# A change to a kernel

A Trainium2 kernel in raw Bass. Each change is traced through the code before it is run; then its result is given, and at the end why.

## The kernel

This version passes the check below. Parts that the changes do not touch are left out, as marked.

~~~python
import numpy as np
import concourse.bass as bass
from concourse import mybir
from contextlib import ExitStack
P = 128
F32 = mybir.dt.float32
ALU = mybir.AluOpType
ACT = mybir.ActivationFunctionType
# ... lines 9 to 14 stand in the diff
    if isinstance(value, int) and value <= 0:
        return
    eng.wait_ge(sem, value)
def slots(eng, n, lag, body):
    for s in range(lag):
        body(s)
    with eng.Fori(lag, n) as s:
        body(s)
    for s in range(n, n + lag):
        body(s)
# ... lines 25 to 27 left out
def inside(i, n):
    return not isinstance(i, int) or 0 <= i < n
def build(nc, x, W_in, W_z, conv_w, conv_b, dt_bias, A_log, D_param, norm_pre_w, norm_gated_w, W_out,
          w_router, w1, b1, w2, b2, c_in, wmod, consts, out):
    NB, T, D = x.shape
    NC = T // P
    NT = NB * NC
    NX = norm_gated_w.shape[0] // P
    DI = NX * P
    NH = A_log.shape[0]
    HD = DI // NH
    NBLK = NX + 2
    KC = conv_w.shape[1]
    NE, _, HID = w1.shape
    NK = HID // P
# ... lines 43 to 58 stand in the diff
            return ctx.enter_context(nc.sbuf_tensor(name, shape, dt))
        def pb(name, shape, dt=F32):
            return ctx.enter_context(nc.psum_tensor(name, shape, dt))
# ... lines 62 to 71 stand in the diff
        cst = sb("cst", [P, C["all"].stop])
        ident, triS, triI = cst[:, 0:P], cst[:, P:2 * P], cst[:, 2 * P:3 * P]
        ropeC, ropeS = cst[:, 3 * P:3 * P + T], cst[:, 3 * P + T:3 * P + 2 * T]
        ones = sb("ones", [P, P])
        eps = sb("eps", [P, 1])
        rows = sb("rows", [64, P])
# ... lines 78 to 88 left out
        wr_sb = sb("wr_sb", [P, NE])
        b2B = sb("b2B", [P, NE, P])
# ... lines 91 to 110 left out
        big = sb("big", [P, 8, T])
# ... lines 112 to 119 left out
        cth = [sb("cth_a", [P, T])[:, :], sb("cth_b", [P, T])[:, :]]
        rhsL = [big[:, 4, :], big[:, 5, :]]
        E4 = [big[:, 6, :], big[:, 7, :]]
        M4 = [sb("M4a", [P, NH * P]), sb("M4b", [P, NH * P])]
        xB = sb("xB", [P, NC, DI + P])
# ... lines 125 to 142 left out
        ms = sb("ms", [P, 2, 1])
# ... lines 144 to 177 stand in the diff
        xtT = yz[:, 0, :].rearrange("p (i d) -> p i d", i=2)
# ... lines 179 to 185 stand in the diff
        s_gd, s_gm, s_ge = sem("gate_diag"), sem("gate_mm"), sem("gate_evac")
# ... lines 187 to 200 left out
        b_sd, b_S, b_Y, b_yo, b_yd, b_ys, b_yz, b_ss = (sem("b_sdec"), sem("b_state"), sem("b_Y"), sem("b_yo"), sem("b_yd"),
# ... lines 202 to 225 stand in the diff
        CONV0, CONV1, CONV_T, CONV2 = -7, -6, -5, -4
# ... lines 227 to 249 left out
        def tiles(eng, stage):
            for u in range(-RING, RING):
                stage(u, u % RING)
            with eng.Fori(1, TILES // RING - 1) as j:
                for u in range(RING):
                    stage(RING * j + u, u)
            for t in range(TILES - RING, TILES + RING):
                stage(t, t % RING)
        def tile(t, u, lag):
# ... lines 259 to 265 stand in the diff
            return ap.unsqueeze(2).broadcast_to([P, NH, n])
# ... lines 267 to 271 left out
        def _(sp):
# ... lines 273 to 284 left out
            def fetch(b, par):
                wait(sp, b_z, NC * (b - 1))
                wait(sp, b_O, NC * (b - 1))
                for i, src in enumerate((hT, qT)):
                    sp.dma_start(hq[:, par, i, :], tokens(src, b)).then_inc(s_hq[par], 16)
# ... lines 290 to 294 left out
            sp.wait_ge(s_md, 16)
# ... lines 296 to 312 stand in the diff
                for k in range(TOPK):
                    sp.dma_start(res[:, b, k, :, :], res_d[k * NTOK + b * T:k * NTOK + (b + 1) * T, :].rearrange(
                        "(c p) d -> p c d", p=P)).then_inc(f_ld[b], 16)
            with sp.Fori(0, NB) as b:
                sp.wait_ge(f_x, b + 1)
                sp.dma_start(out[bass.ds(b, 1), :, :].rearrange("b (c p) d -> p (b c) d", p=P),
                             x_sb[:, bass.ds(b, 1), :, :].rearrange("p b c d -> p (b c) d")).then_inc(d_st, 16)
            sp.wait_ge(d_st, 16 * NB)
        @block.scalar
        def _(act):
# ... lines 323 to 335 left out
            nc.scalar.activation(negA[:, :], hb[:, NH:2 * NH], ACT.Exp).then_inc(s_pra, 1)
            for b in range(NB):
                act.wait_ge(s_gm, b + 1)
                for k in range(NX):
                    nc.scalar.activation(woB[:, b, k, :], bank[g_bank[b % 2]][:, k * P:(k + 1) * P],
                                         ACT.Copy, scale=cols[:, R_NG + k:R_NG + k + 1])
# ... lines 342 to 350 stand in the diff
            act.wait_ge(s_rl2, 1)
            nc.scalar.activation(rstd[:, :], lnv[:, :], ACT.Exp, scale=-0.5).then_inc(s_rs, 1)
# ... lines 353 to 380 left out
            def slot(b, par, c):
# ... lines 382 to 415 left out
                if i := at(b, par, c, -1):
                    k, _, _, cc = i
                    wait(act, b_L, k - 1)
                    for h in range(NH):
                        ins = nc.scalar.activation(rhsL[cc % 2][:, h * P:(h + 1) * P], triI, ACT.Copy,
                                                   scale=dtA[:, bass.ds(k, 1), h])
# ... lines 422 to 436 left out
            act.wait_ge(s_stc, 2)
# ... lines 438 to 459 stand in the diff
                    n, v = i
                    act.wait_ge(e_T, n + 1)
                    wait(act, e_h, n - 1)
                    nc.scalar.activation(xtT[:, v % 2, :], bank[2 + v % 2][:, 0:P], ACT.Copy).then_inc(e_Te, 1)
                if i := tile(t, u, 0):
                    t, u = i
                    act.wait_ge(e_h, t + 1)
                    wait(act, e_o, t - 1)
                    for k in range(NK):
                        ins = nc.scalar.activation(gT[:, u % 2, k * P:(k + 1) * P], bank[u % 2][:, k * P:(k + 1) * P],
# ... lines 470 to 480 stand in the diff
            nc.gpsimd.memset(eps[:, :], EPS).then_inc(s_one, 1)
# ... lines 482 to 491 left out
            def slot(b, par, c):
# ... lines 493 to 522 left out
                if i := at(b, par, c, LAG_T):
# ... lines 524 to 530 left out
                    nc.gpsimd.tensor_tensor(rg[:, q, :], ms[:, q, :], nhalf[:, :], ALU.pow).then_inc(b_rg, 1)
                if i := at(b, par, c, LAG_Y):
                    k, _, _, cc = i
                    pool.wait_ge(b_yd, k + 1)
# ... lines 535 to 561 stand in the diff
# ... lines 562 to 602 left out
# ... lines 603 to 610 stand in the diff
            ins.then_inc(s_gd, 1)
            def stats(b):
                for c in range(NC):
                    ins = nc.vector.bn_stats(st6[:, bass.ds(NC * b + c, 1), :].rearrange("p a m -> p (a m)"),
                                             x_sb[:, bass.ds(b, 1), c, :].rearrange("p b d -> p (b d)"))
                ins.then_inc(s_st, 1)
# ... lines 617 to 634 left out
            def normalise(b, xh):
                for c in range(NC):
                    ins = nc.vector.tensor_scalar(xh[:, c * P:(c + 1) * P],
                                                  x_sb[:, bass.ds(b, 1), c, :].rearrange("p b d -> p (b d)"),
                                                  mv[:, 0, bass.ds(NC * b + c, 1)],
                                                  rstd[:, bass.ds(NC * b + c, 1)], ALU.subtract, ALU.mult)
                return ins
# ... lines 642 to 667 left out
            def link(ins):
                chain[0] += 1
                ins.then_inc(s_link, 1)
                dve.wait_ge(s_link, chain[0])
# ... lines 672 to 757 left out
# ... lines 758 to 872 stand in the diff
                    n, v = i
                    e = dve.value_load(t_exp[0:1, bass.ds(n, 1)], min_val=0, max_val=NE - 1)
                    wait(dve, e_h, n - 1)
                    nc.vector.tensor_copy(w1c[:, v % 2, :], w1_sb[:, bass.ds(e, 1), :].rearrange("p e h -> p (e h)"))
# ... lines 877 to 900 stand in the diff
                nc.vector.tensor_tensor(x_sb[:, b, :, :], x_sb[:, b, :, :], r1, ALU.add).then_inc(f_x, 1)
        @block.tensor
        def _(pe):
            pe.wait_ge(s_cst, 16 * 6)
            nc.tensor.transpose(bank[0][:, 0:NR], rows[0:NR, :], ident[0:NR, 0:NR]).then_inc(s_pre, 1)
# ... lines 906 to 913 left out
            for j in range(6):
                mm = nc.tensor.matmul(bank[1][:, 64 + j * NB:64 + (j + 1) * NB], wmod_sb[:, j * P:(j + 1) * P], siluc[:, 1, :],
# ... lines 916 to 963 left out
            def slot(b, par, c):
# ... lines 965 to 1023 left out
                if i := at(b, par, c, LAG_O):
# ... lines 1025 to 1029 left out
                    for i in range(NX):
                        nc.tensor.matmul(bank[6][:, 2 * P:3 * P], ynT[:, cc % 2, i * P:(i + 1) * P],
                                         woB[:, bass.ds(kb, 1), i, :].rearrange("p b d -> p (b d)"),
                                         start=(i == 0), stop=(i == NX - 1))
# ... lines 1034 to 1066 stand in the diff
                    n, v = i
                    pe.wait_ge(e_ld[v], 16 * (nth(n, v, RING) + 1))
                    wait(pe, e_Te, n - 1)
                    nc.tensor.transpose(bank[2 + v % 2][:, 0:P], xt[:, v, 0:P], ident).then_inc(e_T, 1)
                if i := tile(t, u, 0):
# ... lines 1072 to 1075 left out
                    for k in range(NK):
                        mm = nc.tensor.matmul(bank[v % 2][:, k * P:(k + 1) * P], w1c[:, v % 2, k * P:(k + 1) * P], xtT[:, v % 2, :],
                                              start=True, stop=True)
                    mm.then_inc(e_h, 1)
                if i := tile(t, u, 1):
# ... lines 1081 to 1083 left out
                    for k in range(NK):
                        mm = nc.tensor.matmul(bank[4 + v % 2][:, 0:P], gT[:, v % 2, k * P:(k + 1) * P],
                                              w2c[:, v % 4, k * P:(k + 1) * P], start=(k == 0), stop=(k == NK - 1))
                    mm.then_inc(e_o, 1)
# ... lines 1088 to 1090 left out
NAMES = {"x": "L0_attn_x", "W_in": "L0_attn_W_in", "W_z": "L0_attn_W_zxbcdt", "conv_w": "L0_attn_conv_w",
         "conv_b": "L0_attn_conv_b", "dt_bias": "L0_attn_dt_bias", "A_log": "L0_attn_A_log", "D_param": "L0_attn_D_param",
# ... lines 1093 to 1128 stand in the diff
    from concourse.bass_utils import run_bass_kernel_spmd
# ... lines 1130 to 1137 left out
~~~

## The check

Each version is built for the chip and then run in the instruction-level simulator with its race detector on. The run must end, and the outputs must be finite and agree with the reference within bounds. A version can fail by a data race, a semaphore race, a deadlock, NaN or inf, wrong values, a read of memory that it has not written, or a refusal by the build. The simulator fills memory that was never written with NaN and refuses most reads of bytes that still belong to an earlier tile.

## Change 1, to the kernel above

~~~diff
--- before.py
+++ after.py
@@ -9,6 +9,7 @@
 AX = mybir.AxisListType.X
 EPS = 1e-5
 BIG = 1.0e30
+WHOLE = 8388608.0
 TOPK = 2
 I32, U32 = mybir.dt.int32, mybir.dt.uint32
 def wait(eng, sem, value):
@@ -43,16 +44,11 @@
     ZB, XB0, DT0 = 0, DI, DI + NBLK * P
     assert D == P and T == 512
     NTOK = NB * T
-    REG = NTOK + P
     RING = 8
-    TILES = -(-(TOPK * NTOK // P + NE - 1) // RING) * RING
-    NDUM = RING
-    RW = P + 2
-    RID, RWT = P, P + 1
-    assert TILES - TOPK * NTOK // P <= NDUM
-    C = layout(NB, NC, NE, TILES, NDUM)
-    rows_d = nc.dram_tensor("dispatched_rows", [NE * REG + NDUM * P, RW], F32, kind="Internal").ap()
-    res_d = nc.dram_tensor("expert_results", [TOPK * NTOK + (NE + NDUM) * P, P], F32, kind="Internal").ap()
+    TILES = -(-(TOPK * NT + NE - 1) // RING) * RING
+    C = layout(NB, NC, NE, TILES)
+    h2_d = nc.dram_tensor("second_layernorm_rows", [NTOK, P], F32, kind="Internal").ap()
+    res_d = nc.dram_tensor("expert_results", [TOPK * NTOK + TILES * P, P], F32, kind="Internal").ap()
     mod_d = nc.dram_tensor("modulation_rows", [2, NB, P], F32, kind="Internal").ap()
     with ExitStack() as ctx:
         def sb(name, shape, dt=F32):
@@ -62,10 +58,9 @@
         def sem(name):
             return ctx.enter_context(nc.semaphore(name))
         x_sb = sb("x_sb", [P, NB, NC, P])
-        hold = sb("hold", [P, NB * TOPK * NC * RW])
+        hold = sb("hold", [P, 2 * NB * T])
         qT = hold[:, 0:NB * T].rearrange("p (b t) -> p b t", b=NB)
         hT = hold[:, NB * T:2 * NB * T].rearrange("p (b t) -> p b t", b=NB)
-        xrow = hold[:, :].rearrange("p (b k c r) -> p b k c r", k=TOPK, c=NC, r=RW)
         res = hold[:, 0:2 * NB * T].rearrange("p (b k c d) -> p b k c d", k=TOPK, c=NC, d=P)
         w1_sb = sb("w1_sb", [P, NE, HID])
         w2_sb = sb("w2_sb", [P, NE, NK, P])
@@ -144,34 +139,38 @@
         rg = sb("rg", [P, 2, 1])
         nhalf = sb("nhalf", [P, 1])
         xo = sb("xo", [P, P])
-        xh2, xm, h2T = (big[:, 2 * i:2 * i + 2, :].rearrange("p b t -> p (b t)") for i in range(3))
-        NG = 2 * NC
+        xh2 = [big[:, 2 * i:2 * i + 2, :].rearrange("p b t -> p (b t)") for i in range(2)]
+        xm = [big[:, 4 + 2 * i:6 + 2 * i, :].rearrange("p b t -> p (b t)") for i in range(2)]
+        h2T = M4
         shB, scB = (xbcT[:, 0, 2 * i:2 * i + 2, :].rearrange("p k (a d) -> p (k a) d", d=P) for i in range(2))
-        lg = sb("lg", [P, NG, NE])
-        eq = sb("eq", [P, NG, NE])
-        rest = sb("rest", [P, NG, NE])
-        oh = sb("oh", [P, TOPK, NG, NE])
-        top = sb("top", [P, TOPK, NG])
-        pick = sb("pick", [P, TOPK, NG])
-        ex = sb("ex", [P, NG, NE + 1])
-        zsum = sb("zsum", [P, 2, NG])
-        chosen = sb("chosen", [P, NG, NE])
-        before = sb("before", [P, NG + 1, NE])
-        place = sb("place", [P, NG, NE])
-        where = sb("where", [P, TOPK, NG, NE])
-        posf = sb("posf", [P, TOPK, NG])
-        pos = sb("pos", [P, NB // 2, TOPK * NG], U32)
-        tick = sb("tick", [P, 1])
+        NP = 2 * NC
+        NA = NT * NE
+        def routed(i, n=1):
+            return hold[:, i * NA:(i + n) * NA].rearrange("p (a e) -> p a e", e=NE)
+        lg, eq, rest, chosen, place = (routed(i) for i in range(5))
+        oh, where = (hold[:, i * NA:(i + 2) * NA].rearrange("p (k a e) -> p k a e", k=TOPK, e=NE) for i in (5, 7))
+        scan = [routed(9), routed(10), hold[:, 11 * NA:12 * NA + NE].rearrange("p (a e) -> p a e", e=NE)]
+        ex = hold[:, 13 * NA:14 * NA + NT].rearrange("p (a e) -> p a e", e=NE + 1)
+        cells = hold[:, 15 * NA:15 * NA + TILES * NE]
+        isplace = hold[:, 18 * NA:18 * NA + 16 * P].rearrange("p (i d) -> p i d", d=P)
+        istile = hold[:, 26 * NA:26 * NA + 16 * TILES].rearrange("p (i n) -> p i n", n=TILES)
+        top = sb("top", [P, TOPK, NT])
+        pick = sb("pick", [P, NT])
+        zsum = sb("zsum", [P, NT])
+        wts = sb("wts", [P, TOPK, NT])
+        posf = sb("posf", [P, TOPK * NT])
+        plo = sb("plo", [P, TOPK * NT])
+        phi = sb("phi", [P, TOPK * NT])
         desc = sb("desc", [P, NE])
-        count = sb("count", [P, NE])
-        cmp_ = xB[0:1, 0:2, :].rearrange("p c d -> p (c d)")
-        tiles_e = sb("tiles_e", [1, NE])
-        ends_e = sb("ends_e", [1, NE])
-        tl = cth[0][0:1, 0:4 * TILES].rearrange("p (i n) -> p i n", i=4)
-        t_base = sb("t_base", [1, TILES], I32)
+        tiles_e = sb("tiles_e", [P, NE])
+        ends_e = sb("ends_e", [P, NE])
+        first_e = sb("first_e", [P, NE])
+        E_ = cth[0][:, 0:TILES]
+        tb, tsel = (cth[1][:, i * TILES:(i + 1) * TILES] for i in range(2))
         t_exp = sb("t_exp", [1, TILES], I32)
-        padpos = sb("padpos", [P, NE], U32)
-        xt = sb("xt", [P, RING, RW])
+        src_ix = sb("src_ix", [P, TILES], U32)
+        dst_ix = sb("dst_ix", [P, TILES], U32)
+        xt = sb("xt", [P, RING, P])
         w1c = big[:, 0:2, :]
         w2c = big[:, 2:6, :]
         gT = big[:, 6:8, :]
@@ -179,7 +178,6 @@
         b1c = sb("b1c", [P, 4, NK])
         b2c = M4[0][:, :].rearrange("p (i d) -> p i d", i=4)
         yt = M4[1][:, :].rearrange("p (i d) -> p i d", i=4)
-        idt = [sb(f"idt{i}", [P, 1], U32) for i in range(4)]
         bank = [pb(f"bank{i}", [P, 512]) for i in range(8)]
         s_cst, s_wts, s_x, s_moe = sem("constants_loaded"), sem("weights_loaded"), [sem(f"x_loaded_{b}") for b in range(NB)], sem("moe_weights_loaded")
         s_one, s_pre, s_prd, s_pra = sem("memsets_done"), sem("prep_pe"), sem("prep_dve"), sem("prep_act")
@@ -202,24 +200,20 @@
                                                         sem("b_ysum"), sem("b_yz"), sem("b_ss"))
         b_ms, b_rg, b_yT, b_yTe, b_O, b_xo, b_x2 = (sem("b_ms"), sem("b_rg"), sem("b_yT"), sem("b_yT_evac"), sem("b_out"),
                                                     sem("b_xo"), sem("b_x2"))
-        c_xh, c_T, c_ev, c_lg, c_le = (sem("c_normalised"), sem("c_transposed"), sem("c_columns"), sem("c_logits"),
-                                       sem("c_logits_read"))
         s_link = sem("softplus_link")
         s_mr2 = sem("mod_rows_product")
         s_mr, s_md, s_mb = sem("mod_rows"), sem("mod_rows_stored"), sem("mod_rows_spread")
-        s_dd, s_pd = sem("padding_ids"), sem("padding_tiles_stored")
-        c_row, c_link, c_exi, c_exp, c_cho, c_rk, c_pos = (sem("c_rows"), sem("c_link"), sem("c_exp_in"), sem("c_exp"),
-            sem("c_chosen"), sem("c_ranks"), sem("c_positions"))
-        c_xm, c_bef = sem("c_values"), sem("c_before")
-        c_sc = sem("c_scattered")
-        t_cnt, t_pad, t_tab, t_link, t_psc = (sem("t_counts"), sem("t_pad_ready"), sem("t_table"), sem("t_link"),
-                                              sem("t_padding_scattered"))
+        c_xh, c_sx, c_xm, c_T, c_ev, c_lg, c_h2 = (sem("c_normalised"), sem("c_scaled"), sem("c_shifted"), sem("c_transposed"),
+                                                   sem("c_columns"), sem("c_logits"), sem("c_rows_stored"))
+        c_link, c_exi, c_exp, c_cho, c_scan, c_rk, c_cnt = (sem("c_link"), sem("c_exp_in"), sem("c_exp"), sem("c_chosen"),
+                                                           sem("c_scanned"), sem("c_ranks"), sem("c_counts"))
+        t_pos, t_pl, t_tl, t_mm, t_src, t_tab = (sem("t_positions"), sem("t_isplace"), sem("t_istile"), sem("t_table_product"),
+                                                 sem("t_indices"), sem("t_experts"))
         e_ld = [sem(f"e_loaded_{i}") for i in range(RING)]
-        e_T, e_Te, e_w, e_h, e_g, e_o, e_y, e_id = (sem("e_transposed"), sem("e_columns"), sem("e_weights"), sem("e_hidden"),
-                                                    sem("e_gelu"), sem("e_out"), sem("e_weighted"), sem("e_ids"))
-        e_tk = sem("e_tick")
+        e_T, e_Te, e_w, e_h, e_g, e_o, e_y, e_b = (sem("e_transposed"), sem("e_columns"), sem("e_weights"), sem("e_hidden"),
+                                                    sem("e_gelu"), sem("e_out"), sem("e_result"), sem("e_bias"))
         e_sc = [sem(f"e_scattered_{i}") for i in range(4)]
-        f_ld, f_x, f_link, d_st = [sem(f"f_loaded_{b}") for b in range(NB)], sem("f_x"), sem("f_link"), sem("stored")
+        f_w, f_ld, f_x, f_link, d_st = sem("f_weighted"), [sem(f"f_loaded_{b}") for b in range(NB)], sem("f_x"), sem("f_link"), sem("stored")
         g_bank = (5, 7)
         block = ctx.enter_context(nc.Block())
         LAG_Y, LAG_T, LAG_O = 2, 3, 4
@@ -259,7 +253,6 @@
             return (t - lag, (u - lag) % RING) if inside(t - lag, TILES) else None
         def nth(t, u, ring):
             return t // ring if isinstance(t, int) else (t - u) * (RING // ring) // RING + u // ring
-        LINKS = 18 + NG - 1
         def by_head(ap):
             return ap.rearrange("p (h q) -> p h q", h=NH)
         def per_head(ap, n):
@@ -296,17 +289,10 @@
             sp.wait_ge(b_Y, NC * (NB - 1))
             for i, dst in enumerate((shB, scB)):
                 sp.dma_start(dst, mod_d[i:i + 1, :, :].broadcast_to([P, NB, P])).then_inc(s_mb, 16)
-            sp.wait_ge(t_tab, 1)
-            sp.wait_ge(c_sc, 16 * TOPK * NC * NB)
-            sp.wait_ge(t_psc, 16 * NE)
-            sp.wait_ge(s_pd, 16)
-            def load(t, u):
-                if i := tile(t, u, 0):
-                    t, u = i
-                    base = sp.value_load(t_base[0:1, bass.ds(t, 1)], min_val=0, max_val=NE * REG + (NDUM - 1) * P)
-                    wait(sp, e_y, t - RING + 1)
-                    sp.dma_start(xt[:, u, :], rows_d[bass.ds(base, P), :]).then_inc(e_ld[u], 16)
-            tiles(sp, load)
+            for g in range(NB // 2):
+                sp.wait_ge(c_xm, 2 * g + 2)
+                sp.dma_start(h2_d[g * NP * P:(g + 1) * NP * P, :].rearrange("(n p) d -> p n d", p=P),
+                             xm[g % 2].rearrange("p (n d) -> p n d", d=P)).then_inc(c_h2, 16)
             for i in range(4):
                 sp.wait_ge(e_sc[i], 16 * TILES // 4)
             for b in range(NB):
@@ -342,9 +328,6 @@
                 nc.scalar.activation(gbB[:, b, :], bank[g_bank[b % 2]][:, NX * P:(NX + 1) * P], ACT.Copy).then_inc(s_ge, 1)
             act.wait_ge(s_mr, 1)
             act.dma_start(mod_d.rearrange("i b d -> b i d"), modrow[:, :, :]).then_inc(s_md, 16)
-            act.wait_ge(s_dd, 1)
-            act.dma_start(rows_d[NE * REG:NE * REG + NDUM * P, :].rearrange("(n p) r -> p n r", p=P), xt[:, :, :]
-                          ).then_inc(s_pd, 16)
             act.wait_ge(s_one, 1)
             act.wait_ge(s_stc, 1)
             nc.scalar.activation(lnv[:, :], mv[:, 1, :], ACT.Ln, bias=eps[:, 0:1]).then_inc(s_rl2, 1)
@@ -438,22 +421,13 @@
             nc.scalar.activation(lnv[:, :], mv[:, 1, :], ACT.Ln, bias=eps[:, 0:1]).then_inc(s_rl2, 1)
             act.wait_ge(s_rl2, 2)
             nc.scalar.activation(rstd[:, :], lnv[:, :], ACT.Exp, scale=-0.5).then_inc(s_rs, 1)
-            def phase_c(s):
-                if inside(s, NB // 2):
-                    wait(act, c_lg, s)
-                    for i in range(2):
-                        act.wait_ge(c_T, 2 * s + i + 1)
-                        nc.scalar.activation(h2T[:, i * T:(i + 1) * T], bank[i][:, :], ACT.Copy).then_inc(c_ev, 1)
-                    act.wait_ge(c_xm, 2 * s + 2)
-                    for i in range(2):
-                        ins = nc.scalar.activation(xrow[:, bass.ds(2 * s + i, 1), :, :, 0:P].rearrange("p b k c d -> p (b k) c d"),
-                                                   xm[:, i * T:(i + 1) * T].rearrange("p (a c d) -> p a c d", a=1, c=NC
-                                                                                      ).broadcast_to([P, TOPK, NC, P]), ACT.Copy)
-                    ins.then_inc(c_row, 1)
-                if inside(s - 1, NB // 2):
-                    act.wait_ge(c_exi, s)
-                    nc.scalar.activation(ex[:, :, :], ex[:, :, :], ACT.Exp).then_inc(c_exp, 1)
-            slots(act, NB // 2, 1, phase_c)
+            for g in range(NB // 2):
+                for i in range(2):
+                    act.wait_ge(c_T, 2 * g + i + 1)
+                    wait(act, c_lg, g)
+                    nc.scalar.activation(h2T[i][:, :], bank[i][:, :], ACT.Copy).then_inc(c_ev, 1)
+            act.wait_ge(c_exi, 2)
+            nc.scalar.activation(ex, ex, ACT.Exp).then_inc(c_exp, 1)
             act.preload_act_table(ACT.Gelu_apprx_tanh)
             def gelus(t, u):
                 if i := tile(t, u, -1):
@@ -470,11 +444,15 @@
                                                    ACT.Gelu_apprx_tanh, bias=b1c[:, u % 4, k:k + 1])
                     ins.then_inc(e_g, 1)
             tiles(act, gelus)
+            for b in range(NB):
+                act.wait_ge(f_ld[b], 16 * TOPK)
+                for c in range(NC):
+                    ins = nc.scalar.activation(res[:, b, 0, c, :], res[:, b, 0, c, :], ACT.Copy,
+                                               scale=wts[:, 0, NC * b + c:NC * b + c + 1])
+                ins.then_inc(f_w, 1)
         @block.gpsimd
         def _(pool):
             nc.gpsimd.memset(ones[:, :], 1.0)
-            nc.gpsimd.memset(before[:, :, :], 0.0)
-            nc.gpsimd.memset(xt[:, :, :], 0.0)
             nc.gpsimd.memset(nhalf[:, :], -0.5)
             for e in range(NE):
                 nc.gpsimd.memset(desc[:, e:e + 1], float(NE - e))
@@ -535,27 +513,33 @@
                     wait(pool, b_yz, k)
                     nc.gpsimd.tensor_tensor(ys[:, :], yo[:, :], yd[:, :], ALU.add).then_inc(b_ys, 1)
             phase_b(pool, slot)
+            pool.wait_ge(s_mb, 32)
             for g in range(NB // 2):
-                pool.wait_ge(c_pos, g + 1)
-                pool.wait_ge(c_row, g + 1)
-                for n in range(TOPK * NG):
-                    k, b, c = n // NG, 2 * g + n % NG // NC, n % NC
-                    nc.gpsimd.indirect_dma_start(rows_d, bass.IndirectOffsetOnAxis(pos[:, g, n:n + 1], 0),
-                                                 xrow[:, b, k, c, :], None).then_inc(c_sc, 16)
-            pool.wait_ge(t_pad, 1)
-            for e in range(NE):
-                nc.gpsimd.indirect_dma_start(rows_d, bass.IndirectOffsetOnAxis(padpos[:, e:e + 1], 0), xt[:, e, :], None
-                                             ).then_inc(t_psc, 16)
-            def store(t, u):
-                if i := tile(t, u, 1):
-                    n, v = i
-                    pool.wait_ge(e_id, n + 1)
+                for i in range(2):
+                    pool.wait_ge(c_xh, 2 * g + i + 1)
+                    x3 = xh2[g % 2][:, i * T:(i + 1) * T].rearrange("p (c d) -> p c d", d=P)
+                    nc.gpsimd.tensor_tensor(x3, x3, scB[:, 2 * g + i:2 * g + i + 1, :].broadcast_to([P, NC, P]), ALU.mult
+                                            ).then_inc(c_sx, 1)
+            pool.wait_ge(t_pos, 1)
+            for i in range(TOPK * NT):
+                wait(pool, t_mm, i // 8 - 1)
+                ins = nc.gpsimd.tensor_scalar(istile[:, i % 16, :], cst[:, C["tile"]], phi[:, i:i + 1],
+                                              cst[:, C["ids"]][:, i:i + 1], ALU.is_equal, ALU.mult)
+                if i % 8 == 7:
+                    ins.then_inc(t_tl, 1)
+            pool.wait_ge(c_h2, 16 * NB // 2)
+            pool.wait_ge(t_src, 1)
+            AHEAD = 4
+            for t in range(TILES + AHEAD):
+                if t < TILES:
+                    wait(pool, e_T, t - RING + 1)
+                    nc.gpsimd.indirect_dma_start(xt[:, t % RING, :], None, h2_d,
+                                                 bass.IndirectOffsetOnAxis(src_ix[:, t:t + 1], 0)).then_inc(e_ld[t % RING], 16)
+                if t >= AHEAD:
+                    n = t - AHEAD
                     pool.wait_ge(e_y, n + 1)
-                    wait(pool, e_tk, n)
-                    nc.gpsimd.tensor_tensor(tick[:, :], nhalf[:, :], nhalf[:, :], ALU.add).then_inc(e_tk, 1)
-                    nc.gpsimd.indirect_dma_start(res_d, bass.IndirectOffsetOnAxis(idt[v % 4][:, 0:1], 0), yt[:, v % 4, :], None
-                                                 ).then_inc(e_sc[v % 4], 16)
-            tiles(pool, store)
+                    nc.gpsimd.indirect_dma_start(res_d, bass.IndirectOffsetOnAxis(dst_ix[:, n:n + 1], 0), yt[:, n % 4, :], None
+                                                 ).then_inc(e_sc[n % 4], 16)
         @block.vector
         def _(dve):
             dve.wait_ge(s_pre, 1)
@@ -603,8 +587,6 @@
             dve.wait_ge(s_mr2, 1)
             nc.vector.tensor_copy(modrow[:, 0, :], bank[6][0:NB, 0:P])
             nc.vector.tensor_scalar(modrow[:, 1, :], bank[6][0:NB, P:2 * P], 1.0, None, ALU.add).then_inc(s_mr, 1)
-            dve.wait_ge(s_one, 1)
-            nc.vector.tensor_copy(xt[:, :, RID], cst[:, C["dumid"]]).then_inc(s_dd, 1)
             for dst, g in ((gad, 2), (gbd, 5)):
                 ins = nc.vector.tensor_tensor(dst[:, :, :], ident.unsqueeze(1).broadcast_to([P, NB, P]),
                                               mod[:, g, :].unsqueeze(2).broadcast_to([P, NB, P]), ALU.mult)
@@ -758,115 +740,100 @@
             mean_var(2)
             dve.wait_ge(s_rs, 2)
             dve.wait_ge(s_mb, 32)
-            def route(b):
-                n = [0]
-                def link(ins):
-                    n[0] += 1
-                    ins.then_inc(c_link, 1)
-                    dve.wait_ge(c_link, LINKS * b + n[0])
-                def bc(a):
-                    return a.unsqueeze(2).broadcast_to([P, NG, NE])
-                dsc = desc[:, :].unsqueeze(1).broadcast_to([P, NG, NE])
-                def first_of(src, i):
-                    link(nc.vector.tensor_reduce(top[:, i, :], src, AX, ALU.max))
-                    link(nc.vector.tensor_tensor(eq[:, :, :], src, bc(top[:, i, :]), ALU.is_equal))
-                    link(nc.vector.tensor_tensor(eq[:, :, :], eq[:, :, :], dsc, ALU.mult))
-                    link(nc.vector.tensor_reduce(pick[:, i, :], eq[:, :, :], AX, ALU.max))
-                    link(nc.vector.tensor_tensor(oh[:, i, :, :], eq[:, :, :], bc(pick[:, i, :]), ALU.is_equal))
-                dve.wait_ge(c_lg, b + 1)
-                nc.vector.tensor_copy(lg[:, :, :].rearrange("p c e -> p (c e)"), bank[2][:, 0:NG * NE]).then_inc(c_le, 1)
-                dve.wait_ge(c_le, b + 1)
-                first_of(lg[:, :, :], 0)
-                link(nc.vector.scalar_tensor_tensor(out=rest[:, :, :], in0=oh[:, 0, :, :], scalar=-BIG, in1=lg[:, :, :],
-                                                    op0=ALU.mult, op1=ALU.add))
-                first_of(rest[:, :, :], 1)
-                nc.vector.tensor_tensor(chosen[:, :, :], oh[:, 0, :, :], oh[:, 1, :, :], ALU.add).then_inc(c_cho, 1)
-                nc.vector.tensor_tensor(ex[:, :, NE], top[:, 1, :], top[:, 0, :], ALU.subtract)
-                nc.vector.tensor_tensor(ex[:, :, 0:NE], lg[:, :, :], bc(top[:, 0, :]), ALU.subtract).then_inc(c_exi, 1)
-                dve.wait_ge(c_cho, b + 1)
-                for i in range(NG):
-                    ins = nc.vector.tensor_tensor(before[:, i + 1, :], before[:, i, :], chosen[:, i, :], ALU.add)
-                    if i < NG - 1:
-                        link(ins)
-                ins.then_inc(c_bef, 1)
-                dve.wait_ge(c_exp, b + 1)
-                link(nc.vector.tensor_reduce(zsum[:, 0, :], ex[:, :, 0:NE], AX, ALU.add))
-                link(nc.vector.reciprocal(zsum[:, 1, :], zsum[:, 0, :]))
-                def column(k, i):
-                    return xrow[:, bass.ds(2 * b, 2), k, :, i]
-                def halves(a):
-                    return a.rearrange("p (b c) -> p b c", b=2)
-                nc.vector.tensor_copy(column(0, RWT), halves(zsum[:, 1, :]))
-                nc.vector.tensor_tensor(column(1, RWT), halves(ex[:, :, NE]), halves(zsum[:, 1, :]), ALU.mult)
-                for k in range(TOPK):
-                    ins = nc.vector.tensor_copy(column(k, RID), cst[:, C["ids"]].rearrange("p (b n) -> p b n", b=NB)[
-                        :, bass.ds(2 * b, 2), k * NC:(k + 1) * NC])
-                link(ins)
-                dve.wait_ge(c_rk, b + 1)
-                link(nc.vector.tensor_copy(before[:, 0, :], before[:, NG, :]))
-                link(nc.vector.tensor_tensor(place[:, :, :], bank[3][:, 0:NG * NE].rearrange("p (c e) -> p c e", e=NE),
-                                             cst[:, C["region"]].unsqueeze(1).broadcast_to([P, NG, NE]), ALU.add))
-                for k in range(TOPK):
-                    ins = nc.vector.tensor_tensor(where[:, k, :, :], oh[:, k, :, :], place[:, :, :], ALU.mult)
-                link(ins)
-                nc.vector.tensor_reduce(posf[:, :, :].rearrange("p k c -> p (k c)"),
-                                        where[:, :, :, :].rearrange("p k c e -> p (k c) e"), AX, ALU.add).then_inc(c_link, 1)
-                n[0] += 1
-                assert n[0] == LINKS, n[0]
-                dve.wait_ge(c_link, LINKS * (b + 1))
-                nc.vector.tensor_copy(pos[:, bass.ds(b, 1), :].rearrange("p b n -> p (b n)"),
-                                      posf[:, :, :].rearrange("p k c -> p (k c)")).then_inc(c_pos, 1)
-            def phase_c(s):
-                if inside(s, NB // 2):
-                    wait(dve, c_T, 2 * s)
-                    wait(dve, c_row, s)
+            for g in range(NB // 2 + 1):
+                if g < NB // 2:
+                    wait(dve, c_xm, 2 * g - 2)
                     for i in range(2):
-                        normalise(2 * s + i, xh2[:, i * T:(i + 1) * T]).then_inc(c_xh, 1)
-                    x3, m3 = (a.rearrange("p (b c d) -> p b c d", b=2, c=NC) for a in (xh2, xm))
+                        normalise(2 * g + i, xh2[g % 2][:, i * T:(i + 1) * T]).then_inc(c_xh, 1)
+                if g > 0:
                     for i in range(2):
-                        dve.wait_ge(c_xh, 4 * s + i + 1)
-                        nc.vector.tensor_tensor(x3[:, i], x3[:, i], scB[:, bass.ds(2 * s + i, 1), :].broadcast_to([P, NC, P]),
-                                                ALU.mult).then_inc(c_xh, 1)
-                    for i in range(2):
-                        dve.wait_ge(c_xh, 4 * s + i + 3)
-                        ins = nc.vector.tensor_tensor(m3[:, i], x3[:, i], shB[:, bass.ds(2 * s + i, 1), :].broadcast_to(
-                            [P, NC, P]), ALU.add).then_inc(c_xm, 1)
-                    dve.wait_ge(c_xm, 2 * s + 2)
-                if inside(s - 1, NB // 2):
-                    route(s - 1)
-            slots(dve, NB // 2, 1, phase_c)
+                        b, part = 2 * (g - 1) + i, slice(i * T, (i + 1) * T)
+                        dve.wait_ge(c_sx, b + 1)
+                        wait(dve, c_T, b - 3)
+                        wait(dve, c_h2, 16 * (g - 2))
+                        nc.vector.tensor_tensor(xm[(g - 1) % 2][:, part].rearrange("p (c d) -> p c d", d=P),
+                                                xh2[(g - 1) % 2][:, part].rearrange("p (c d) -> p c d", d=P),
+                                                shB[:, b:b + 1, :].broadcast_to([P, NC, P]), ALU.add).then_inc(c_xm, 1)
             nlink = [0]
             def link(ins):
                 nlink[0] += 1
-                ins.then_inc(t_link, 1)
-                dve.wait_ge(t_link, nlink[0])
-            dve.wait_ge(t_cnt, 1)
-            link(nc.vector.tensor_copy(count[:, :], bank[2][:, 64:64 + NE]))
-            nc.vector.tensor_tensor(padpos[:, :], count[:, :], cst[:, C["padpos"]], ALU.add)
-            dve.wait_ge(s_pd, 16)
-            nc.vector.tensor_copy(xt[:, :, RID], cst[:, C["padid"]]).then_inc(t_pad, 1)
-            def wide(ap, n, e):
-                return ap.unsqueeze(1).broadcast_to([1, n, e])
-            def long(ap, n, e):
-                return ap.unsqueeze(2).broadcast_to([1, n, e])
-            def cells(n, e):
-                return cmp_[0:1, 0:n * e].rearrange("p (n e) -> p n e", e=e)
-            tile_no, E_, start, base = cst[0:1, C["tile"]], tl[:, 0, :], tl[:, 1, :], tl[:, 2, :]
-            link(nc.vector.tensor_tensor(cells(NE, NT), long(count[0:1, :], NE, NT), wide(cst[0:1, C["steps"]], NE, NT), ALU.is_gt))
-            link(nc.vector.tensor_reduce(tiles_e[:, :], cells(NE, NT), AX, ALU.add))
-            link(nc.vector.tensor_tensor(cells(NE, NE), cst[0:1, C["upto"]].rearrange("p (n e) -> p n e", e=NE),
-                                         wide(tiles_e[:, :], NE, NE), ALU.mult))
-            link(nc.vector.tensor_reduce(ends_e[:, :], cells(NE, NE), AX, ALU.add))
-            link(nc.vector.tensor_tensor(cells(TILES, NE), long(tile_no, TILES, NE), wide(ends_e[:, :], TILES, NE), ALU.is_ge))
-            link(nc.vector.tensor_reduce(E_, cells(TILES, NE), AX, ALU.add))
-            link(nc.vector.tensor_tensor(cells(TILES, NE), cells(TILES, NE), wide(tiles_e[:, :], TILES, NE), ALU.mult))
-            link(nc.vector.tensor_reduce(start, cells(TILES, NE), AX, ALU.add))
-            link(nc.vector.tensor_tensor(base, tile_no, start, ALU.subtract))
-            link(nc.vector.tensor_scalar(base, base, float(P), None, ALU.mult))
-            link(nc.vector.scalar_tensor_tensor(out=base, in0=E_, scalar=float(REG), in1=base, op0=ALU.mult, op1=ALU.add))
-            nc.vector.tensor_copy(t_base[:, :], base)
-            link(nc.vector.tensor_scalar(E_, E_, float(NE - 1), None, ALU.min))
-            nc.vector.tensor_copy(t_exp[:, :], E_).then_inc(t_tab, 1)
+                ins.then_inc(c_link, 1)
+                dve.wait_ge(c_link, nlink[0])
+            def bc(a):
+                return a.unsqueeze(2).broadcast_to([P, a.shape[1], NE])
+            def per_expert(a, n):
+                return a.unsqueeze(1).broadcast_to([P, n, NE])
+            def first_of(src, i):
+                link(nc.vector.tensor_reduce(top[:, i, :], src, AX, ALU.max))
+                link(nc.vector.tensor_tensor(eq, src, bc(top[:, i, :]), ALU.is_equal))
+                link(nc.vector.tensor_tensor(eq, eq, per_expert(desc[:, :], NT), ALU.mult))
+                link(nc.vector.tensor_reduce(pick[:, :], eq, AX, ALU.max))
+                link(nc.vector.tensor_tensor(oh[:, i, :, :], eq, bc(pick[:, :]), ALU.is_equal))
+            dve.wait_ge(c_lg, NB // 2)
+            link(nc.vector.tensor_copy(hold[:, 0:NA], bank[2][:, 0:NA]))
+            first_of(lg, 0)
+            nc.vector.tensor_tensor(ex[:, :, 0:NE], lg, bc(top[:, 0, :]), ALU.subtract).then_inc(c_exi, 1)
+            link(nc.vector.scalar_tensor_tensor(out=rest, in0=oh[:, 0, :, :], scalar=-BIG, in1=lg, op0=ALU.mult, op1=ALU.add))
+            first_of(rest, 1)
+            nc.vector.tensor_tensor(ex[:, :, NE], top[:, 1, :], top[:, 0, :], ALU.subtract).then_inc(c_exi, 1)
+            link(nc.vector.tensor_tensor(chosen, oh[:, 0, :, :], oh[:, 1, :, :], ALU.add))
+            src, reach, step = chosen, 1, 0
+            while reach < NT:
+                dst = scan[2][:, 1:, :] if 2 * reach >= NT else scan[step % 2]
+                nc.vector.tensor_copy(dst[:, 0:reach, :], src[:, 0:reach, :])
+                if 2 * reach >= NT:
+                    nc.vector.memset(scan[2][:, 0:1, :], 0.0)
+                ins = nc.vector.tensor_tensor(dst[:, reach:, :], src[:, reach:, :], src[:, 0:NT - reach, :], ALU.add)
+                if 2 * reach >= NT:
+                    ins.then_inc(c_scan, 1)
+                else:
+                    link(ins)
+                src, reach, step = dst, 2 * reach, step + 1
+            dve.wait_ge(c_exp, 1)
+            link(nc.vector.tensor_reduce(zsum[:, :], ex[:, :, 0:NE], AX, ALU.add))
+            link(nc.vector.reciprocal(wts[:, 0, :], zsum[:, :]))
+            nc.vector.tensor_tensor(wts[:, 1, :], ex[:, :, NE], wts[:, 0, :], ALU.mult)
+            dve.wait_ge(c_rk, 1)
+            steps = cells[:, 0:NE * NT].rearrange("p (e n) -> p e n", n=NT)
+            upto = cells[:, 0:NE * NE].rearrange("p (n e) -> p n e", e=NE)
+            link(nc.vector.tensor_copy(first_e[:, :], bank[3][:, NA:NA + NE]))
+            link(nc.vector.tensor_tensor(steps, first_e[:, :].unsqueeze(2).broadcast_to([P, NE, NT]),
+                                         cst[:, C["steps"]].unsqueeze(1).broadcast_to([P, NE, NT]), ALU.is_gt))
+            link(nc.vector.tensor_reduce(tiles_e[:, :], steps, AX, ALU.add))
+            link(nc.vector.tensor_tensor(upto, cst[:, C["upto"]].rearrange("p (n e) -> p n e", e=NE),
+                                         per_expert(tiles_e[:, :], NE), ALU.mult))
+            link(nc.vector.tensor_reduce(ends_e[:, :], upto, AX, ALU.add))
+            link(nc.vector.tensor_tensor(first_e[:, :], ends_e[:, :], tiles_e[:, :], ALU.subtract))
+            link(nc.vector.tensor_scalar(first_e[:, :], first_e[:, :], float(P), -1.0, ALU.mult, ALU.add))
+            link(nc.vector.tensor_tensor(place, bank[3][:, 0:NA].rearrange("p (a e) -> p a e", e=NE),
+                                         per_expert(first_e[:, :], NT), ALU.add))
+            for k in range(TOPK):
+                ins = nc.vector.tensor_tensor(where[:, k, :, :], oh[:, k, :, :], place, ALU.mult)
+            link(ins)
+            link(nc.vector.tensor_reduce(posf[:, :], where[:, :, :, :].rearrange("p k a e -> p (k a) e"), AX, ALU.add))
+            link(nc.vector.tensor_scalar(phi[:, :], posf[:, :], -(P - 1) / 2.0, 1.0 / P, ALU.add, ALU.mult))
+            link(nc.vector.tensor_scalar(phi[:, :], phi[:, :], WHOLE, None, ALU.add))
+            link(nc.vector.tensor_scalar(phi[:, :], phi[:, :], -WHOLE, None, ALU.add))
+            nc.vector.scalar_tensor_tensor(out=plo[:, :], in0=phi[:, :], scalar=-float(P), in1=posf[:, :], op0=ALU.mult,
+                                           op1=ALU.add).then_inc(t_pos, 1)
+            dve.wait_ge(t_pos, 1)
+            for i in range(TOPK * NT):
+                wait(dve, t_mm, i // 8 - 1)
+                ins = nc.vector.tensor_scalar(isplace[:, i % 16, :], cst[:, C["lane"]], plo[:, i:i + 1], None, ALU.is_equal)
+                if i % 8 == 7:
+                    ins.then_inc(t_pl, 1)
+            spans = cells.rearrange("p (n e) -> p n e", e=NE)
+            link(nc.vector.tensor_tensor(spans, bc(cst[:, C["tile"]]), per_expert(ends_e[:, :], TILES), ALU.is_ge))
+            link(nc.vector.tensor_reduce(E_, spans, AX, ALU.add))
+            nc.vector.tensor_scalar(t_exp[:, :], E_[0:1, :], float(NE - 1), None, ALU.min).then_inc(t_tab, 1)
+            dve.wait_ge(t_mm, TOPK * NT // 8)
+            link(nc.vector.tensor_copy(tb, bank[4][:, 0:TILES]))
+            link(nc.vector.scalar_tensor_tensor(out=tsel, in0=tb, scalar=0.0, in1=cst[:, C["nobody"]], op0=ALU.is_equal, op1=ALU.mult))
+            link(nc.vector.scalar_tensor_tensor(out=tsel, in0=tb, scalar=-1.0, in1=tsel, op0=ALU.add, op1=ALU.add))
+            link(nc.vector.tensor_copy(dst_ix[:, :], tsel))
+            link(nc.vector.tensor_scalar(tsel, tb, NTOK + 0.5, -float(NTOK), ALU.is_ge, ALU.mult))
+            link(nc.vector.scalar_tensor_tensor(out=tsel, in0=tb, scalar=-1.0, in1=tsel, op0=ALU.add, op1=ALU.add))
+            nc.vector.tensor_scalar(src_ix[:, :], tsel, 0.0, None, ALU.max).then_inc(t_src, 1)
             dve.wait_ge(t_tab, 1)
             def experts(t, u):
                 if i := tile(t, u, -1):
@@ -877,24 +844,22 @@
                     wait(dve, e_o, n - 3)
                     nc.vector.tensor_copy(w2c[:, v % 4, :], w2_sb[:, bass.ds(e, 1), :, :].rearrange("p e k d -> p (e k d)"))
                     nc.vector.tensor_copy(b1c[:, v % 4, :], cols[:, bass.ds(NK * e + R_B1, NK)]).then_inc(e_w, 1)
-                    dve.wait_ge(e_ld[v], 16 * (nth(n, v, RING) + 1))
                     wait(dve, e_y, n - 3)
-                    nc.vector.tensor_scalar(b2c[:, v % 4, :], b2B[:, bass.ds(e, 1), :].rearrange("p e d -> p (e d)"),
-                                            xt[:, v, RWT:RWT + 1], None, ALU.mult)
-                    wait(dve, e_sc[v % 4], 16 * nth(n, v, 4))
-                    nc.vector.tensor_copy(idt[v % 4][:, :], xt[:, v, RID:RID + 1]).then_inc(e_id, 1)
+                    nc.vector.tensor_copy(b2c[:, v % 4, :], b2B[:, bass.ds(e, 1), :].rearrange("p e d -> p (e d)")).then_inc(e_b, 1)
                 if i := tile(t, u, 1):
                     n, v = i
                     dve.wait_ge(e_o, n + 1)
-                    dve.wait_ge(e_id, n + 1)
+                    dve.wait_ge(e_b, n + 1)
                     wait(dve, e_sc[v % 4], 16 * nth(n, v, 4))
-                    nc.vector.scalar_tensor_tensor(out=yt[:, v % 4, :], in0=bank[4 + v % 2][:, 0:P], scalar=xt[:, v, RWT:RWT + 1],
-                                                   in1=b2c[:, v % 4, :], op0=ALU.mult, op1=ALU.add).then_inc(e_y, 1)
+                    nc.vector.tensor_tensor(yt[:, v % 4, :], bank[4 + v % 2][:, 0:P], b2c[:, v % 4, :], ALU.add).then_inc(e_y, 1)
             tiles(dve, experts)
             for b in range(NB):
-                dve.wait_ge(f_ld[b], 16 * TOPK)
+                dve.wait_ge(f_w, b + 1)
                 r0, r1 = res[:, b, 0, :, :], res[:, b, 1, :, :]
-                nc.vector.tensor_tensor(r0, r0, r1, ALU.add).then_inc(f_link, 1)
+                for c in range(NC):
+                    ins = nc.vector.scalar_tensor_tensor(out=r0[:, c, :], in0=r1[:, c, :], scalar=wts[:, 1, NC * b + c:NC * b + c + 1],
+                                                         in1=r0[:, c, :], op0=ALU.mult, op1=ALU.add)
+                ins.then_inc(f_link, 1)
                 dve.wait_ge(f_link, 2 * b + 1)
                 nc.vector.tensor_tensor(r1, r0, gbB[:, b:b + 1, :].broadcast_to([P, NC, P]), ALU.mult).then_inc(f_link, 1)
                 dve.wait_ge(f_link, 2 * b + 2)
@@ -1034,33 +999,31 @@
                     nc.tensor.matmul(bank[6][:, 3 * P:4 * P], hq[:, kpar, 1, cc * P:(cc + 1) * P], tokens(gad, kb),
                                      start=True, stop=True).then_inc(b_O, 1)
             phase_b(pe, slot)
-            def phase_c(s):
-                if inside(s, NB // 2):
-                    for i in range(2):
-                        pe.wait_ge(c_xm, 2 * s + i + 1)
-                        wait(pe, c_ev, 2 * s + i - 1)
-                        for c in range(NC):
-                            mm = nc.tensor.transpose(bank[i][:, c * P:(c + 1) * P],
-                                                     xm[:, i * T + c * P:i * T + (c + 1) * P], ident)
-                        mm.then_inc(c_T, 1)
-                    wait(pe, c_le, s)
-                    for n in range(NG):
-                        pe.wait_ge(c_ev, 2 * s + n // NC + 1)
-                        mm = nc.tensor.matmul(bank[2][:, n * NE:(n + 1) * NE], h2T[:, n * P:(n + 1) * P], wr_sb[:, :],
-                                              start=True, stop=True)
-                    mm.then_inc(c_lg, 1)
-                if inside(s - 1, NB // 2):
-                    pe.wait_ge(c_cho, s)
-                    wait(pe, c_pos, s - 1)
-                    pe.wait_ge(c_bef, s)
-                    nc.tensor.matmul(bank[3][:, 0:NG * NE], triI, chosen[:, :, :].rearrange("p c e -> p (c e)"),
-                                     start=True, stop=False)
-                    mm = nc.tensor.matmul(bank[3][:, 0:NG * NE], ones[:, :],
-                                          before[:, 0:NG, :].rearrange("p c e -> p (c e)"), start=False, stop=True)
-                    mm.then_inc(c_rk, 1)
-            slots(pe, NB // 2, 1, phase_c)
-            pe.wait_ge(c_pos, NB // 2)
-            nc.tensor.matmul(bank[2][:, 64:64 + NE], ones[:, :], before[:, 0, :], start=True, stop=True).then_inc(t_cnt, 1)
+            for g in range(NB // 2):
+                for i in range(2):
+                    pe.wait_ge(c_xm, 2 * g + i + 1)
+                    wait(pe, c_ev, 2 * g + i - 1)
+                    for c in range(NC):
+                        mm = nc.tensor.transpose(bank[i][:, c * P:(c + 1) * P],
+                                                 xm[g % 2][:, i * T + c * P:i * T + (c + 1) * P], ident)
+                    mm.then_inc(c_T, 1)
+                for n in range(NP):
+                    pe.wait_ge(c_ev, 2 * g + n // NC + 1)
+                    mm = nc.tensor.matmul(bank[2][:, (g * NP + n) * NE:(g * NP + n + 1) * NE],
+                                          h2T[n // NC][:, n % NC * P:(n % NC + 1) * P], wr_sb[:, :], start=True, stop=True)
+                mm.then_inc(c_lg, 1)
+            pe.wait_ge(c_scan, 1)
+            nc.tensor.matmul(bank[3][:, 0:NA], triI, hold[:, 3 * NA:4 * NA], start=True, stop=False)
+            nc.tensor.matmul(bank[3][:, 0:NA], ones[:, :], hold[:, 11 * NA:12 * NA], start=False, stop=True)
+            nc.tensor.matmul(bank[3][:, NA:NA + NE], ones[:, :], scan[2][:, NT, :], start=True, stop=True).then_inc(c_rk, 1)
+            for i in range(TOPK * NT):
+                if i % 8 == 0:
+                    pe.wait_ge(t_pl, i // 8 + 1)
+                    pe.wait_ge(t_tl, i // 8 + 1)
+                mm = nc.tensor.matmul(bank[4][:, 0:TILES], isplace[:, i % 16, :], istile[:, i % 16, :],
+                                      start=(i == 0), stop=(i == TOPK * NT - 1))
+                if i % 8 == 7:
+                    mm.then_inc(t_mm, 1)
             pe.wait_ge(s_moe, 32)
             def experts(t, u):
                 if i := tile(t, u, -1):
@@ -1093,36 +1056,31 @@
          "norm_pre_w": "L0_attn_norm_pre_w", "norm_gated_w": "L0_attn_norm_gated_w", "W_out": "L0_attn_W_out",
          "w_router": "L0_ffn_w_router", "w1": "L0_ffn_w1", "b1": "L0_ffn_b1", "w2": "L0_ffn_w2", "b2": "L0_ffn_b2",
          "c_in": "L0_c", "wmod": "L0_wmod"}
-def layout(NB, NC, NE, TILES, NDUM):
+def layout(NB, NC, NE, TILES):
     T, parts, at = NC * P, {}, 3 * P
-    for name, n in (("cos", T), ("sin", T), ("ids", NB * TOPK * NC), ("region", NE), ("padpos", NE), ("padid", NE),
-                    ("dumid", NDUM), ("tile", TILES), ("steps", NB * NC), ("upto", NE * NE)):
+    for name, n in (("cos", T), ("sin", T), ("ids", TOPK * NB * NC), ("lane", P), ("tile", TILES), ("nobody", TILES),
+                    ("steps", NB * NC), ("upto", NE * NE)):
         parts[name] = slice(at, at + n)
         at += n
     parts["all"] = slice(0, at)
     return parts
 def constants(NB, T, NE):
-    NC, NTOK = T // P, NB * T
-    NT, REG = NB * NC, NTOK + P
-    NDUM = 8
+    NTOK, NT = NB * T, NB * T // P
     TILES = -(-(TOPK * NT + NE - 1) // 8) * 8
     k, l = np.arange(P)[:, None], np.arange(P)[None, :]
     inv_freq = np.float32(1.0) / np.float32(10000.0) ** (np.arange(0, 8, 2, dtype=np.float32) / np.float32(8))
     ang = (np.arange(T, dtype=np.float32)[None, :] * inv_freq.astype(np.float32)[:, None]).astype(np.float32)
     cos = np.tile(np.cos(ang), (P // 4, 1))
     sin = np.tile(np.concatenate([-np.sin(ang), np.sin(ang)]), (P // 8, 1))
-    b, h, c = (a.reshape(1, -1) for a in np.meshgrid(np.arange(NB), np.arange(TOPK), np.arange(NC), indexing="ij"))
-    e = np.arange(NE)[None, :]
+    e = np.arange(NE)
     def rows(a):
         return np.broadcast_to(a, (P, a.shape[-1]))
     parts = [k == l, k > l, k <= l, cos, sin,
-             h * NTOK + b * T + c * P + k,
-             rows(e * REG - 1),
-             e * REG + k,
-             TOPK * NTOK + e * P + k,
-             TOPK * NTOK + NE * P + np.arange(NDUM)[None, :] * P + k,
-             rows(np.arange(TILES)[None, :]), rows(P * np.arange(NT)[None, :]),
-             rows((e[0][None, :] <= e[0][:, None]).reshape(1, -1))]
+             1 + P * np.arange(TOPK * NT)[None, :] + k,
+             rows(l), rows(np.arange(TILES)[None, :]),
+             1 + TOPK * NTOK + P * np.arange(TILES)[None, :] + k,
+             rows(P * np.arange(NT)[None, :]),
+             rows((e[None, :] <= e[:, None]).reshape(1, -1))]
     return np.concatenate(parts, axis=1).astype(np.float32)
 def kernel(**inputs):
     import concourse.bacc as bacc
~~~

### Trace

**Step 1. The diff, hunk by hunk.**
- Constants: `WHOLE = 8388608.0` is added.
- DRAM: `rows_d` goes, `h2_d` [NTOK, P] comes, `res_d` is resized, and `REG`, `NDUM` and `RW` go.
- - `hold` becomes 2·NB·T columns, aliased by `qT`, `hT`, `res` and the larger routing arrays.
- `xh2` and `xm` become two buffers each in `big`, and `h2T = M4`. New: `wts`, `phi`, `plo`, `src_ix`, `dst_ix`. `xt` is P wide.
- Semaphores: `c_sx`, `c_h2`, `c_scan`, `t_pos`, `t_pl`, `t_tl`, `t_mm`, `t_src`, `e_b` and `f_w` are added.
- SP stores `xm` to `h2_d` on `c_h2`; the ring loads move to a Pool gather.
- ACT: evacuation into `h2T`, one Exp over `ex`, a final scale by `wts`.
- Pool: multiplies by `scB`, builds `istile`, gathers and scatters.
- DVE: two-stage normalise/shift, one routing pass, tables, experts without weights, weighted sum.
- PE: transposes, logits in bank 2, ranks in bank 3, tables in bank 4.
- Host: `layout` and `constants` change.

**Step 2. Sizes in `hold`.** NB and NE are not printed. The regions need 18·NA + 2048 ≤ 26·NA, so NA ≥ 256, which NB = 8 and NE = 8 meet (NT = 32, TILES = 72). Then `cells` ends at 3840+576 = 4416 ≤ 4608, `isplace` ends at 6656 = 26·NA, and `istile` ends at 6656+1152 = 7808 ≤ 8192. `ex` ends at 3616 < 3840 and `scan[2]` at 3080 < 3328. Bank 3 uses 264 of 512 columns. All of it fits.

**Step 3. Is `hold` still in use when `lg` is written?** DVE waits `c_lg` ≥ NB//2. PE raises that after its phase B, where some products use the fetched `hq` and the others read `hT` directly, earlier on PE, which completes in order. The fetches that read `hT` and `qT` have therefore landed.

**Step 4. The double-buffered `xm`.** DVE at g = 1 writes group 0 (`xm[0]`), at g = 2 group 1 (`xm[1]`), at g = 3 group 2 (`xm[0]` again), at g = 4 group 3 (`xm[1]`). Against the transposes: at b = 4, `wait(dve, c_T, b - 3)` asks 1, the transposes of b = 0; at b = 5 it asks 2. PE completes in order, so that reader is closed.

**Step 5. The other reader of `xm` is the store.** SP runs
`sp.wait_ge(c_xm, 2 * g + 2)` and `sp.dma_start(h2_d[...], xm[g % 2]...).then_inc(c_h2, 16)`.
Store 0 is issued at `c_xm` ≥ 2 and store 1 at `c_xm` ≥ 4. SP does not wait for store 0 before issuing store 1. DVE guards the overwrite with `wait(dve, c_h2, 16 * (g - 2))`: at g = 3 it asks 16 and at g = 4 it asks 32.

Can store 1 be in flight when DVE waits for 16? Its condition `c_xm` ≥ 4 is met by DVE at the end of g = 2, just before the g = 3 wait. Both stores add to `c_h2` and no instruction orders them. The Trainium skill's DMA page says a semaphore climbs as each engine finishes, that completion is not FIFO per issuing engine, and that two DMAs in flight on one semaphore can meet a wait before the first has landed. So 16 may consist partly of store 1's increments while store 0 still reads `xm[0]`, which DVE then overwrites. At g = 4 the same holds for 32, with stores 0, 1 and 2.

Does another wait close it? The `c_T` wait concerns PE only, and `c_sx` concerns Pool only. Pool's `pool.wait_ge(c_h2, 16 * NB // 2)` is the full total of 64, sound but far later. Nothing closes it. Elsewhere, where it waits for only some of the transfers in flight, the kernel gives them separate semaphores: `s_hq[par]`, `e_ld[u]`, `e_sc[v % 4]`, `f_ld[b]`. `c_h2` departs from that.

**Step 6. `xh2` and `h2T`.** `wait(dve, c_xm, 2 * g - 2)` at g = 2 asks 2, so group 0's `xh2[0]` has been consumed. Pool multiplies in place after `c_xh` and DVE reads after `c_sx` ≥ b+1. ACT overwrites `h2T` only after `c_lg` ≥ g. All closed.

**Step 7. Routing scan.** reach = 1, 2, 4, 8 alternates `scan[0]` and `scan[1]`; reach 16 writes `scan[2][:, 1:]`, 32 entries, with entry 0 zeroed. `triI` on `chosen` plus ones on `hold[:, 11 * NA:12 * NA]` gives a 1-based rank. The third matmul's `start=True` clears bits of bank 3 only after the sum is complete. `first_e` = 128·start − 1 makes `posf` 0-based. Correct.

**Step 8. Is `phi` the floor of `posf`/128?** For p = 0, (0 − 63.5)/128 = −0.49609. Adding 8388608 gives 8388607.504. Below 2^23 the fp32 step is 0.5, so the stored value is 8388607.5 and `phi` = −0.5. For p = 31, −0.2539 also rounds to −0.5; for p = 32, −0.2461 gives 0. For p = 100, 0.285 gives 0, and p = 128 gives 0.504, hence 1. So positions 0 to 31 fail. Their `istile` compare never matches a tile, so `tb` is 0 there and `dst_ix` takes the nobody rows. The corresponding rows of `res_d` are never written, and the final load brings in NaN. Some token always holds position 0, so this is certain too, but it is met later.

**Step 9. Tables and rings.** `isplace` and `istile` have 16 slots in batches of 8. For i = 16, `wait(..., t_mm, 1)` covers the first batch. Bank 4 is copied after `t_mm` = 8. Gather t waits `e_T` ≥ t−7, and scatter n waits `e_y` ≥ n+1. `yt` reuse waits on its own `e_sc`. With AHEAD = 4, gather t+4 needs `e_T` for t−4 only, so no cycle forms.

**Step 10. Weighing.** Two faults stand. `c_h2` is shared by unordered stores with intermediate waits of 16 and 32; this is structural and is reached before routing starts. The rounding fault at 2^23 yields unwritten result rows and NaN at the very end. The race detector should meet the `c_h2` wait first, so the forecast is a semaphore race, with NaN as the runner-up.

Verdict before the run: it fails with a semaphore race (chance of passing: 4 in 100).

### Result

The version failed with a semaphore race.

~~~text
SemaphoreRace: DVE (I-4484) waits for semaphore $192 c_rows_stored >= 16, which can be met by SP (I-128) (incremented it to 16) and also by SP (I-130) (incremented it to 32): on hardware the wait may pass after either.
~~~

## Trying a fix

Step 5 found it: `c_rows_stored` is `c_h2`, I-4484 is DVE's g = 3 wait for 16, and I-128 and I-130 are stores 0 and 1. The repair counts stores per `xm` buffer. Step 8's `WHOLE` fault, hidden behind it, also holds and needs a spacing of 1.

~~~diff
--- before.py
+++ after.py
@@ -10,5 +10,5 @@
 EPS = 1e-5
 BIG = 1.0e30
-WHOLE = 8388608.0
+WHOLE = 12582912.0
 TOPK = 2
 I32, U32 = mybir.dt.int32, mybir.dt.uint32
@@ -205,5 +205,5 @@
         s_mr, s_md, s_mb = sem("mod_rows"), sem("mod_rows_stored"), sem("mod_rows_spread")
         c_xh, c_sx, c_xm, c_T, c_ev, c_lg, c_h2 = (sem("c_normalised"), sem("c_scaled"), sem("c_shifted"), sem("c_transposed"),
-                                                   sem("c_columns"), sem("c_logits"), sem("c_rows_stored"))
+                                                   sem("c_columns"), sem("c_logits"), [sem(f"c_rows_stored_{i}") for i in range(2)])
         c_link, c_exi, c_exp, c_cho, c_scan, c_rk, c_cnt = (sem("c_link"), sem("c_exp_in"), sem("c_exp"), sem("c_chosen"),
                                                            sem("c_scanned"), sem("c_ranks"), sem("c_counts"))
@@ -293,5 +293,5 @@
                 sp.wait_ge(c_xm, 2 * g + 2)
                 sp.dma_start(h2_d[g * NP * P:(g + 1) * NP * P, :].rearrange("(n p) d -> p n d", p=P),
-                             xm[g % 2].rearrange("p (n d) -> p n d", d=P)).then_inc(c_h2, 16)
+                             xm[g % 2].rearrange("p (n d) -> p n d", d=P)).then_inc(c_h2[g % 2], 16)
             for i in range(4):
                 sp.wait_ge(e_sc[i], 16 * TILES // 4)
@@ -528,5 +528,6 @@
                 if i % 8 == 7:
                     ins.then_inc(t_tl, 1)
-            pool.wait_ge(c_h2, 16 * NB // 2)
+            for i in range(2):
+                pool.wait_ge(c_h2[i], 16 * ((NB // 2 + 1 - i) // 2))
             pool.wait_ge(t_src, 1)
             AHEAD = 4
@@ -751,5 +752,5 @@
                         dve.wait_ge(c_sx, b + 1)
                         wait(dve, c_T, b - 3)
-                        wait(dve, c_h2, 16 * (g - 2))
+                        wait(dve, c_h2[(g - 1) % 2], 16 * ((g - 1) // 2))
                         nc.vector.tensor_tensor(xm[(g - 1) % 2][:, part].rearrange("p (c d) -> p c d", d=P),
                                                 xh2[(g - 1) % 2][:, part].rearrange("p (c d) -> p c d", d=P),
~~~

At g = 3 and 4 DVE waits for 16 on its buffer's own semaphore. Store 2 or 3 adds there only after `c_xm` shows that wait passed. Pool asks 32 of each, so the total stays 64. At 12582912 fp32 steps by 1, and fractions within 0.49609 of a whole number round to the tile number. One more semaphore is needed; the count appears to fit. The unprinted lines and the untested later stages remain the main risk. Chance of passing: 82 in 100.

The patched version passed the check.

The run passes with both hunks together; it was not run on a chip. Splitting `c_h2` by buffer cures the race, takes no order beyond what each `xm` buffer needs, and gives up only one more semaphore. No run tested `WHOLE` alone, so that hunk rests on step 8's arithmetic. "Pool asks 32 of each" holds for step 2's guess of NB = 8. The printed lines show no further place to mend.

## Why change 1 failed

The deciding rule is in the Trainium skill's DMA page: completion is not FIFO per issuing engine, and two DMAs in flight on one semaphore can pass a wait before the first has landed. Before the change no DMA read `xm`. ACT copied it into `xrow`, which had a place for each group, and `wait(dve, c_row, s)` held DVE until ACT's instruction had completed.

With one counter per buffer, the next store on it is ordered after DVE's wait through `c_xm`, so an increment that the wait did not count cannot meet it. A chip could store overwritten rows in `h2_d`; not run.

The rule for `WHOLE` is fp32 spacing: a sum just below 2^23 is kept in steps of 0.5, and one between 2^23 and 2^24 in steps of 1, so only the larger constant rounds every small negative value to a whole number.

The trace in hindsight. The forecast was right, and by the right cause. Step 5 decided it. Step 2 rested on a guess of NB = 8 and NE = 8, and step 3 on the left-out calls of `fetch` and the left-out phase B lines. The first result settles the `c_h2` question only. Step 8's second fault recomputes correctly: with 8388608.0 position 0 gives `phi` = -0.5. The NaN that step 8 predicts was never seen in a run: the race was reported first, and the patch mended both faults at once.

To carry over. When several DMAs add to one semaphore and a wait asks for only part of their total, look at each increment that the wait does not count. If it is ordered neither after the wait nor after the increments that the wait counts, reaching the threshold does not show that the earlier DMA has finished.
